# A change to a kernel

A Trainium2 kernel in raw Bass. Each change is traced through the code before it is run; then its result is given, and at the end why.

## The inputs

From the reference program:

~~~python
kernel_name = 'mk_macaron_d1_jaxref_r4_24a286'
~~~

The reference program's inputs, by name, type and shape:

~~~text
L0_attn_x: float32 [2, 2048, 256]
L0_attn_Wq: float32 [256, 256]
L0_attn_bq: float32 [256]
L0_attn_Wk: float32 [256, 256]
L0_attn_bk: float32 [256]
L0_attn_Wv: float32 [256, 256]
L0_attn_bv: float32 [256]
L0_attn_Wo: float32 [256, 256]
L0_attn_bo: float32 [256]
L0_ffn_gate_w: float32 [16, 256]
L0_ffn_Wg: float32 [16, 512, 256]
L0_ffn_Wu: float32 [16, 512, 256]
L0_ffn_Wd: float32 [16, 256, 512]
L0_ffn_Ws_g: float32 [512, 256]
L0_ffn_Ws_u: float32 [512, 256]
L0_ffn_Ws_d: float32 [256, 512]
~~~

## The kernel

This version passes the check below. Parts that the changes do not touch are left out, as marked.

~~~python
from contextlib import ExitStack
import numpy as np
B, S, D = 2, 2048, 256
N = B * S
P = 128
NT = N // P
TPB = S // P
NQ = NT // 4
E, F = 16, 512
CAP = S * 2 // E
H, HD = 16, 16
VW = HD + 1
DC = D // P
FC = F // P
ROW = D + E
WQ = 16
EPS = 1e-5
# ... lines 18 to 24 stand in the diff
BIASED = 62
TURNED = 16
NBITS = 30
# ... lines 28 to 32 left out
class Signal:
    def __init__(self, sem, by):
        self.sem, self.by, self.base, self.total = sem, by, 0, 0
    def part(self, ins, amount):
        ins.then_inc(self.sem, amount)
        self.total += amount
    def done(self, ins):
        self.part(ins, self.by)
    def bump(self, eng):
# ... lines 42 to 48 stand in the diff
class Steps:
    def __init__(self, sem, names):
        self.sem, self.names, self.K = sem, names, len(names)
        self.at = {n: k for k, n in enumerate(names)}
# ... lines 53 to 57 left out
    def wait(self, eng, name, i, d=0):
        v = self.value(name, i, d)
        if isinstance(v, int) and v <= 0:
            return
        eng.wait_ge(self.sem, v)
    def done(self, ins, name):
        assert self.names[self.next] == name, (self.names[self.next], name)
        self.next = (self.next + 1) % self.K
        ins.then_inc(self.sem, 1)
    def skip(self, eng, i, names):
        first = self.at[names[0]]
        v = i * self.K + first
        if v > 0:
            eng.wait_ge(self.sem, v)
# ... lines 72 to 74 left out
        eng.sem_inc(self.sem, len(names))
# ... lines 76 to 82 left out
class Program:
    def __init__(self, nc, ins, out):
        import concourse.bass as bass
        from concourse import mybir
        self.nc, self.bass, self.ins, self.out = nc, bass, ins, out
# ... lines 88 to 90 left out
        def dram(name, shape):
            return nc.dram_tensor(name, shape, self.f32, kind="Internal").ap()
        self.x1 = dram("x_after_ffn1", [N, D])
# ... lines 94 to 96 left out
        self.shift = dram("shift", [B * H, 2, S])
    def counter(self, name, by=1):
        if name not in self.signals:
            self.signals[name] = Signal(self.own.sem(name), by)
        return self.signals[name]
    def region(self, st, name, size):
        at = self.nc.sbuf_base + -self.nc.sbuf_base % 32
        st.sb(name, [P, size // 4])
        assert self.nc.sbuf_base == at + size
        return lambda n_, shape, dt, off=0: self.nc.alloc_sbuf_tensor_at(
            f"{name}_{n_}_{self.nc.next_id()}", shape, dt, offset=at + off)
    def settle(self, eng):
        eng.sem_inc(self.settled, 1)
    def scope(self):
        st = ExitStack()
        nc = self.nc
        tag = f"{nc.next_id()}_"
        st.sb = lambda name, shape, dt=self.f32: st.enter_context(nc.sbuf_tensor(tag + name, shape, dt))
        st.ps = lambda name, shape, dt=self.f32: st.enter_context(nc.psum_tensor(tag + name, shape, dt))
        st.sem = lambda name: st.enter_context(nc.semaphore(tag + name))
        st.steps = lambda name, names: Steps(st.sem(name), names)
# ... lines 118 to 120 left out
    def load_stack(self, eng, dst, a, b, head, sem):
        tab, ds = self.head_rows(a, b), self.bass.ds
        for lo, n in ((0, 2 * HD), (2 * HD, HD)) if a == 0 else ((0, HD), (HD, 2 * HD)):
            eng.dma_start(dst[lo:lo + n, :].bitcast(self.f32), tab[0:n, ds(head - b * H, 1), :]).then_inc(sem, 16)
# ... lines 125 to 128 left out
    def load_constants(self, st):
        nc, ALU = self.nc, self.ALU
        self.ident = st.sb("ident", [P, P])
        self.tri = st.sb("tri", [P, P], self.bf16)
        self.ones = st.sb("ones", [P, P], self.bf16)
        self.ones32 = st.sb("ones32", [P, P])
        G = P // WQ
        route = st.sb("route", [P, P + G + 8 + 1 + B * E + P])
# ... lines 137 to 141 left out
        self.same_expert = route[:, P + G + 9 + B * E:]
        self.bits = st.sb("bits", [P, NBITS], self.i32)
        self.powers = st.sb("powers", [P, NBITS])
# ... lines 145 to 154 stand in the diff
            s_in, s_id, s_gate, s_cast = self.own.sem("in"), self.own.sem("ident_in"), self.own.sem("gate_in"), self.own.sem("cast")
            @blk.sync
            def _(sp):
                def load_x(q):
                    self.counter(f"x{q}", 16).done(sp.dma_start(self.first_x[:, q, :, :], self.ins["x"].rearrange("(q t p) d -> q p t d", t=4, p=P)[q]))
                load_x(0)
                sp.dma_start(self.ident[:, :], self.ins["c_ident"]).then_inc(s_id, 16)
                sp.dma_start(raw[:, :], self.ins["c_masks"]).then_inc(s_in, 16)
                sp.dma_start(self.bits[:, :], self.ins["c_bits"]).then_inc(s_in, 16)
                sp.dma_start(gate[:, :, :], self.ins["gate_wT"].rearrange("(c p) e -> p c e", p=P)).then_inc(s_gate, 16)
                sp.dma_start(route[:, :], self.ins["c_route"]).then_inc(s_id, 16)
                for q in range(1, EARLY):
# ... lines 167 to 169 left out
            def _(g):
                for tt in range(TPB):
                    g.memset(self.tile_of[:, tt, :], float(tt))
            @blk.vector
            def _(dve):
                dve.memset(self.ones32[:, :], 1.0)
                dve.memset(self.eps[:, :], EPS)
                dve.memset(self.gate[:, :, :].bitcast(self.f32), 0.0).then_inc(s_cast, 1)
                dve.wait_ge(s_in, 32)
                for k, m in enumerate((self.tri, self.ones)):
                    dve.tensor_copy(m[:, :], raw[:, k * P:(k + 1) * P])
# ... lines 181 to 183 left out
                at = 3 * 2 * E
                dve.tensor_copy(self.gate[:, :, at:at + E], gate[:, :, :]).then_inc(s_cast, 1)
                dve.wait_ge(s_cast, 2)
# ... lines 187 to 193 stand in the diff
        KN = 6
        with self.scope() as t, nc.Block() as blk:
            KB = 1024
            region = lambda name, size: self.region(t, name, size)
            base = nc.sbuf_base + -nc.sbuf_base % 32
            assert base == self.stage_at
            weights_at = [region("weights0", 24 * KB)]
            raw = [t.sb("raw_g", [P, DC, F]), t.sb("raw_u", [P, DC, F])]
            columns_at = [region(f"columns{h}", 32 * KB) for h in range(2)]
            raw.append(t.sb("raw_d", [P, FC, D]))
            assert nc.sbuf_base == base + XQ_AT
            hidden_at = region("hidden", 32 * KB)
            weights_at.append(region("weights1", 24 * KB))
            XT = [columns_at[h]("XT", [P, J, DC, W], f32r) for h in range(2)]
            wts = [weights_at[k]("wts", [P, 6, DC * F], f32r) for k in range(2)]
            xn_all = weights_at[0]("xn", [P, KN, 4, D], f32)
            hT = [hidden_at(f"hT{h}", [P, 2, FC, W], f32r, 16 * KB * h) for h in range(2)]
            xq_all = hidden_at("xq", [P, J, 4, D], f32)
            gl, hf = t.sb("gl", [P, 2, W]), t.sb("hf", [P, 2, W])
            eo = t.sb("eo", [P, 2, 4, D])
# ... lines 214 to 218 left out
            st6, mv = t.sb("st6", [P, 2, 4, 6]), t.sb("mv", [P, 2, 4, 2])
            std, rstd, shift = (t.sb(n_, [P, 2, 4]) for n_ in ("std", "rstd", "shift"))
# ... lines 221 to 233 left out
            pG, pU = (lambda b: pGU[:, b, :]), (lambda b: pGU[:, 2 + b, :])
# ... lines 235 to 238 left out
            def xq(q):
                return held(q) if ready else (self.first_x if q < first else xq_all)[:, q, :, :]
            def xn(q):
# ... lines 242 to 249 left out
            s_x = [sig(f"x{q}", 16) for q in range(J)]
# ... lines 251 to 254 left out
            s_so = [sig(f"shared_out{k}", 16) for k in range(2)]
            s_rows = [sig(f"gathered{k}", 64) for k in range(2)]
            s_sc = [sig(f"scattered{k}", 64) for k in range(2)]
            s_lg, s_lgT = sig("pe_lg"), sig("act_lgT")
            s_LT, s_L, s_turned, s_T, s_G, s_U, s_D, s_tot, s_rpe = (sig("pe_" + n_) for n_ in
                ("LT", "L", "rows", "T", "G", "U", "D", "tot", "route"))
            s_std, s_xn, s_xh, s_ex, s_gelu, s_hh, s_wh = (sig("act_" + n_) for n_ in
                ("std", "xn", "xh", "ex", "gelu", "hh", "wh"))
            s_st6, s_mv, s_rstd, s_shift, s_xl, s_soft, s_rowed, s_mul, s_hl, s_ev, s_wl, s_wt, s_dif, s_cnt, s_v, s_go, s_hot, s_idx = (
# ... lines 264 to 270 left out
            TE = TPB * E
# ... lines 272 to 277 left out
            hi, lo = t.sb("hi", [P, B * TE], bf16), t.sb("lo", [P, B * TE], bf16)
# ... lines 279 to 405 left out
            tv, xv, ov = quads(self.table[:, 0:D]), quads(x), quads(out)
# ... lines 407 to 413 left out
            def _(sp):
                def load_x(q):
                    s_x[q].done(sp.dma_start(xq(q), xv[q]))
                def load_weight(e, w):
                    s_wl.wait(sp, 3 * (e - 1) + w + 1)
                    s_raw[w].done(sp.dma_start(raw[w][:, :, :], expert_src[w][e]))
                def load_residual(d):
                    s_so[d % 2].wait(sp, d // 2)
# ... lines 422 to 433 left out
                for w in range(3):
                    s_wls.wait(sp, w + 1)
                    s_raw[w].done(sp.dma_start(raw[w][:, :, :], expert_src[w][0]))
                with nc.allow_non_contiguous_dma(reason="64-byte rows"):
                    for b in range(B):
                        for j in range(4):
                            s_scores.part(sp.dma_start(self.table[:, D:ROW].rearrange("(b j t p) e -> b j p t e", b=B, t=4, p=P)[b][j],
# ... lines 441 to 444 left out
                    load_weight(1, w)
                for d in range(4, J):
                    load_residual(d)
# ... lines 448 to 457 stand in the diff
                    if q >= ready:
                        t_.wait_ge(*s_xn.at(q - ready + 1))
# ... lines 460 to 465 left out
                    for j in range(4):
                        for c in range(DC):
                            m = t_.transpose(pT(q, c)[:, j * P:(j + 1) * P], xn(q)[:, j, c * P:(c + 1) * P], self.ident[:, :])
                    s_LT.done(m)
                def logits(q):
                    t_.wait_ge(*s_xl.at(2 * (q + 1)))
                    b, r = q // 4, q % 4
                    for c in range(DC):
# ... lines 474 to 490 left out
                def gu(s, f, hook={}):
                    i = s - 1
                    n, k, col = 4 * i + f, slot(i), column(i)
                    if f == 0:
# ... lines 495 to 497 left out
                        else:
                            s_wl.wait(t_, 3 * (i - J) + 2)
# ... lines 500 to 509 left out
                def rows_down(d, q, c, to):
                    k = slot(d)
                    rows_ = slice(q * P, (q + 1) * P)
                    return self.product3(t_, to, hT[0][:, d % 2, c, rows_], hT[1][:, d % 2, c, rows_],
                                         weight(k, 2, 0)[:, c, :], weight(k, 2, 1)[:, c, :], c == 0, c == FC - 1)
                def down(s, h, hook={}):
                    d = s - 2
                    if h == 0:
# ... lines 518 to 520 left out
                        else:
                            s_wl.wait(t_, 3 * (d - J) + 3)
# ... lines 523 to 532 left out
                def last_down(d):
                    t_.wait_ge(*s_hl.at(4 * d + FC - 1))
                    s_wl.wait(t_, 3 * (d - J) + 3)
# ... lines 536 to 544 left out
                def turn(item, c):
                    if c == 0:
                        s_rows[item % 2].wait(t_, (item - J) // 2 + 1)
                    if item > J:
                        s_xl.wait(t_, 2 * (item - 1) + c + 1)
# ... lines 550 to 579 left out
                for s in range(J + 1, NI + 2):
                    if s <= NI:
                        gu(s, 0)
                        gu(s, 1)
                    if s < NI:
                        turn(s, 0)
                        turn(s, 1)
                    if s > NI:
                        last_down(NI - 1)
                    elif s > J + 1:
                        down(s, 0)
                        down(s, 1)
# ... lines 592 to 597 stand in the diff
                    n = q - ready
                    a.wait_ge(*s_mv.at(n + 1))
                    s_rstd.wait(a, n - 1)
                    s_std.done(a.activation(std[:, n % 2, :], mv[:, n % 2, :, 1], ACT.Sqrt, bias=self.eps[:, :]))
                def normalize(q):
                    n = q - ready
                    a.wait_ge(*s_shift.at(n + 1))
                    if ready:
# ... lines 606 to 609 left out
                    for j in range(4):
                        m = a.activation(xn(q)[:, j, :], xq(q)[:, j, :], ACT.Identity, bias=shift[:, n % 2, j:j + 1],
                                         scale=rstd[:, n % 2, j:j + 1])
                    s_xn.done(m)
                def columns(q):
                    a.wait_ge(*s_LT.at(q + 1))
                    for c in range(DC):
                        s_xh.done(a.activation(XT[0][:, q, c, :], pT(q, c), ACT.Copy))
                def gathered(item):
                    s_U.wait(a, 4 * (item - 1))
                    for c in range(DC):
                        s_T.wait(a, 2 * (item - J) + c + 1)
# ... lines 622 to 630 left out
                def hidden(s, f):
# ... lines 632 to 637 left out
                    if f == 0:
                        s_D.wait(a, 2 * (i - 1))
                    s_hh.done(a.activation(hT[0][:, i % 2, f, :], hf[:, f % 2, :], ACT.Copy))
                def split(item, w):
                    s_raw[w].wait(a, item - J + 2)
# ... lines 643 to 646 left out
                    elif w < 2:
                        s_U.wait(a, 4 * (item - 1))
                    else:
                        s_D.wait(a, 2 * (item - 1))
# ... lines 651 to 682 left out
                a.wait_ge(*s_xn.at(J - ready))
                for s in range(1, NI + 1):
                    if s == J + 1:
                        gathered(J)
                    if J < s < NI:
# ... lines 688 to 692 left out
                        split(J, s - 1)
                    if J < s < NI:
                        gathered(s)
# ... lines 696 to 701 stand in the diff
                    n = q - ready
                    if not ready:
                        v.wait_ge(*s_x[q].at(1))
                    s_mv.wait(v, n - 1)
                    for j in range(4):
                        m = v.bn_stats(st6[:, n % 2, j, :], xq(q)[:, j, :])
                    s_st6.done(m)
                    v.wait_ge(*s_st6.at(n + 1))
                    s_std.wait(v, n - 1)
                    s_shift.wait(v, n - 1)
                    self.settle(v)
                    for j in range(4):
                        m = v.bn_aggr(mv[:, n % 2, j, :], st6[:, n % 2, j, :])
                    s_mv.done(m)
                def scale(q):
                    n = q - ready
                    v.wait_ge(*s_std.at(n + 1))
                    s_xn.wait(v, n - 1)
                    s_rstd.done(v.reciprocal(rstd[:, n % 2, :], std[:, n % 2, :]))
                    v.wait_ge(*s_rstd.at(n + 1))
                    s_shift.done(v.scalar_tensor_tensor(shift[:, n % 2, :], mv[:, n % 2, :, 0], -1.0, rstd[:, n % 2, :],
                                                        ALU.mult, ALU.mult))
                def low_columns(q):
                    for c in range(DC):
                        v.wait_ge(*s_xh.at(2 * q + c + 1))
                        s_xl.done(v.tensor_tensor(XT[1][:, q, c, :], pT(q, c), XT[0][:, q, c, :].bitcast(f32), ALU.subtract))
# ... lines 728 to 775 left out
                def gathered(item):
                    for c in range(DC):
                        v.wait_ge(*s_xh.at(2 * item + c + 1))
                        s_xl.done(v.tensor_tensor(XT[1][:, column(item), c, :], turned(c),
                                                  XT[0][:, column(item), c, :].bitcast(f32), ALU.subtract))
                def evacuate(s, h):
                    d = s - 2
                    k = d % 2
                    if h == 0:
                        if d < J:
                            v.wait_ge(*s_res[k].at(d // 2 + 1))
                        else:
                            s_so[k].wait(v, J // 2)
                            s_sc[k].wait(v, (d - J) // 2)
                            s_wt.wait(v, d - J + 1)
                    v.wait_ge(*s_D.at(2 * d + h + 1))
# ... lines 792 to 798 left out
                def evacuate_last(d):
                    k = d % 2
                    s_sc[k].wait(v, (d - J) // 2)
# ... lines 802 to 806 left out
                def gate_weights(item):
                    s_ev.wait(v, 2 * (item - 1))
                    col = xr[:, item % 2, :, :].rearrange("p q w -> p w q")[:, D + item - J:D + item - J + 1, :]
                    s_wt.done(v.tensor_copy(wt[:, item % 2, :].unsqueeze(1), col))
                def split(item, w):
                    s_wh.wait(v, 3 * (item - J + 1) + w + 1)
# ... lines 813 to 881 left out
                for s in range(J + 1, NI + 2):
# ... lines 883 to 889 left out
                    if s < NI:
                        gathered(s)
                        split(s, 1)
                    if s > NI:
                        evacuate_last(NI - 1)
# ... lines 895 to 897 left out
                    if s < NI:
                        gate_weights(s)
                        split(s, 2)
                    if s <= NI:
                        mul(s, 2)
# ... lines 903 to 908 stand in the diff
                    k, e = item % 2, item - J
                    if e >= 2:
                        s_T.wait(g, 2 * (e - 1))
                        s_wt.wait(g, e - 1)
                    self.settle(g)
                    rows_ = idx[:, e, :, :].rearrange("p b h -> p (b h)")
                    for q in range(4):
                        s_rows[k].part(g.indirect_dma_start(xr[:, k, q, :], None, self.table[:, :],
                                                            bass.IndirectOffsetOnAxis(rows_[:, q:q + 1], 0)), 16)
                def scatter(item):
                    k, e = item % 2, item - J
                    if e == 0:
                        for n_ in range(2):
                            s_so[n_].wait(g, J // 2)
                    else:
                        s_sc[1 - k].wait(g, (e - 1) // 2 + 1)
                    rows_ = idx[:, e, :, :].rearrange("p b h -> p (b h)")
                    for q in range(4):
                        if item == NI - 1:
                            g.wait_ge(*s_evq.at(q + 1))
                            self.settle(g)
# ... lines 930 to 937 stand in the diff
                        s_wh.done(g.tensor_copy(weight(1, w, 0), raw[w][:, :, :]))
                    s_wh.wait(g, w + 1)
                    n = weight(1, w, 0).shape[1] // 2
                    for half in range(2):
                        part = slice(half * n, (half + 1) * n)
                        m = g.tensor_tensor(weight(1, w, 1)[:, part, :], raw[w][:, part, :], weight(1, w, 0)[:, part, :].bitcast(f32),
                                            ALU.subtract)
                    s_wls.done(m)
                for q in range(ready, J):
                    if ready:
                        split_shared(q - ready)
                    g.wait_ge(*s_xn.at(q - ready + 1))
                    if not ready and q >= KN:
                        s_stored[q % KN].wait(g, 1)
                    s_stored[ring(q)].done(g.dma_start(tv[q], xn(q)))
                    if not ready and 3 <= q <= 5:
# ... lines 954 to 966 left out
                for s in range(J + 1, NI + 2):
                    if J + 1 < s + 1 < NI and s > J:
# ... lines 969 to 971 left out
        for made in self.signals.values():
            made.base = made.total
    def projections(self, st, x):
        nc, ALU, ACT, bass, AX = self.nc, self.ALU, self.ACT, self.bass, self.AX
# ... lines 976 to 992 stand in the diff
            half = [both[:, :, h, :, :] for h in range(2)]
            squares = t.sb("squares", [P, 6, W], bf16)
            norm, top = t.sb("norm", [P, J // 2]), t.sb("top", [P, 1])
            best, prod = t.sb("best", [1, 2]), t.sb("prod", [1, 1])
            zero, warm = self.sq_at("zero", [B * H, 512], f32), t.sb("warm", [1, 1])
            pX = t.ps("pX", [P, DC, W])
            pQ = t.ps("pQ", [P, 3, W])
# ... lines 1000 to 1014 stand in the diff
            s_clear = self.s_clear
            xv = x.rearrange("(q t p) d -> q p t d", t=4, p=P)
            @blk.sync
# ... lines 1018 to 1024 stand in the diff
                        sp.wait_ge(*s_lo.at(n + 1))
                    else:
                        sp.wait_ge(*s_last.at(n - POOL_LOW + 1))
                    bb, cc = q // (J // B), q % (J // B)
# ... lines 1029 to 1036 stand in the diff
                        load(k + 1)
                    part = slice(k * W, (k + 1) * W)
                    s_trig[min(k, 1)].done(sp.dma_start(trig[:, :, part], self.ins["c_rope"][:, :, part]))
                sp.wait_ge(*s_clear.at(1))
                s_zero.done(sp.dma_start(self.shift.rearrange("h c (k s) -> h (c k) s", s=512),
                                         zero[:, :].unsqueeze(1).to_broadcast([B * H, 2 * S // 512, 512])))
                load(3)
                for q in range(J):
                    if q + 4 < J:
                        load(q + 4)
                    for half_ in range(2):
                        store(2 * q + half_)
                        if (q, half_) in HEAD_AFTER:
                            hh = HEAD_AFTER.index((q, half_))
                            sp.wait_ge(*s_clear.at(3))
                            sp.wait_ge(*s_zero.at(1))
# ... lines 1053 to 1055 left out
            def _(t_):
                def turn(q):
                    t_.wait_ge(*s_xn.at(q + 1))
                    for c in range(DC):
                        s_xl.wait(t_, 2 * (q - 1) + c + 1)
                        for j in range(4):
                            m = t_.transpose(pX[:, c, j * P:(j + 1) * P], xn[:, q % 2, j, c * P:(c + 1) * P], self.ident[:, :])
                        s_T.done(m)
# ... lines 1064 to 1070 stand in the diff
                        m = self.product3(t_, pQ[:, n % 3, :], w[0][:, c, cols], w[1][:, c, cols],
                                          xT[0][:, q % 2, c, :], xT[1][:, q % 2, c, :], c == 0, c == DC - 1)
# ... lines 1073 to 1079 stand in the diff
                            t_.matmul(pQ[:, 0, :], w[h][:, c, cols], xT[0][:, 0, c, :], start=(c, h) == (0, 0), stop=False)
                    for c in range(DC):
                        t_.wait_ge(*s_xl.at(c + 1))
                        m = t_.matmul(pQ[:, 0, :], w[0][:, c, cols], xT[1][:, 0, c, :], start=False, stop=c == DC - 1)
                    s_Q.done(m)
                def values(q):
                    for r in range(2):
                        s_ve.wait(t_, 2 * (q - 1) + r + 1)
                        for j in range(2):
                            tok = slice((2 * r + j) * P, (2 * r + j + 1) * P)
                            for c in range(DC):
                                m = self.product3(t_, pV[:, r, j, :], xT[0][:, q % 2, c, tok], xT[1][:, q % 2, c, tok],
                                                  w[0][:, c, 2 * D:], w[1][:, c, 2 * D:], c == 0, c == DC - 1)
                        s_V.done(m)
                def norms(q):
                    t_.wait_ge(*s_sq.at(4 * (q + 1)))
                    s_norm.wait(t_, q // 2)
                    for a_ in range(2):
                        at = 64 * a_ + 32 * (q % 2)
# ... lines 1099 to 1106 stand in the diff
                        m = t_.transpose(pX[:, c, j * P:(j + 1) * P], xn[:, 0, j, c * P:(c + 1) * P], self.ident[:, :])
                        if j == 3:
                            s_T.done(m)
# ... lines 1110 to 1123 left out
                norms(J - 1)
                t_.wait_ge(*s_top.at(1))
                s_tt.done(t_.transpose(pN[0:1, 0:P], top[:, :], self.ident[:, :]))
# ... lines 1127 to 1141 stand in the diff
                def columns(q):
                    s_V.wait(a, 2 * (q - 1))
                    for c in range(DC):
                        a.wait_ge(*s_T.at(2 * q + c + 1))
                        s_xh.done(a.activation(xT[0][:, q % 2, c, :], pX[:, c, :], ACT.Copy))
                def square(n):
                    a.wait_ge(*s_turn.at(n + 1))
                    s_N.wait(a, (n - 6) // 4 + 1)
                    a.wait_ge(*s_c.at(1))
                    s_sq.done(a.activation(squares[:, n % 6, :], pQ[:, n % 3, :], ACT.Square, bias=bias[:, n % 4:n % 4 + 1]))
                def high(n):
                    a.wait_ge(*(s_y.at(n + 1) if n < 2 * J - 1 else s_last_y.at(1)))
                    self.s_rows[n % KS].wait(a, n // KS)
                    s_hi.done(a.activation(half[0][:, n % KS, :, :], turns[n % 3][:, 0:2, :], ACT.Copy))
                def value(q):
                    for r in range(2):
                        a.wait_ge(*s_V.at(2 * q + r + 1))
                        dst = self.vres[:, 4 * q + 2 * r:4 * q + 2 * r + 2, 0:H * VW].rearrange("p t (h w) -> p t h w", w=VW)
                        a.wait_ge(*s_clear.at(2))
# ... lines 1161 to 1170 stand in the diff
                    square(4 * q + 1)
                    if q >= 1:
                        high(2 * q - 1)
                    if q + 2 < J:
                        deviation(q + 2)
                    if q + 1 < J:
                        columns(q + 1)
# ... lines 1178 to 1182 left out
                    value(q)
                high(2 * J - 1)
                a.activation(warm[:, :], self.eps[0:1, :], ACT.Exp)
# ... lines 1186 to 1211 stand in the diff
                    for c in range(DC):
                        v.wait_ge(*s_xh.at(2 * q + c + 1))
                        s_xl.done(v.tensor_tensor(xT[1][:, q % 2, c, :], pX[:, c, :], xT[0][:, q % 2, c, :].bitcast(f32), ALU.subtract))
                def rotate(n):
                    q, u, k = n // 4, n % 2, n // 2 % 3
                    v.wait_ge(*s_Q.at(n + 1))
                    v.wait_ge(*s_c.at(1))
                    if n < 4 * (S // W):
                        v.wait_ge(*(s_trig[1].at(S // W - 1) if q else s_trig[0].at(1)))
                    s_lo.wait(v, n // 2 - 2)
                    at = (q % (J // B)) * W
                    for to, cs in ((u, 0), (3 - u, 1)):
                        m = v.scalar_tensor_tensor(turns[k][:, to, :], pQ[:, n % 3, :], bias[:, n % 4:n % 4 + 1],
                                                   trig[:, cs, at:at + W], ALU.add, ALU.mult)
                    s_turn.done(m)
                def largest(q):
                    v.wait_ge(*s_N.at(q + 1))
                    s_norm.done(v.tensor_reduce(norm[:, q // 2:q // 2 + 1], pN[:, :], AX.X, ALU.max))
                s_set.done(v.memset(head_of[:, :], 0.0))
# ... lines 1231 to 1241 stand in the diff
                    if q + 2 < J:
                        statistics(q + 2)
                        scale(q + 2)
                    if q + 1 < J:
                        low_columns(q + 1)
# ... lines 1247 to 1250 left out
                def low(n):
                    v.wait_ge(*s_hi.at(n + 1))
                    s_last.done(v.tensor_tensor(half[1][:, n % KS, :, :], turns[n % 3][:, 0:2, :],
                                                half[0][:, n % KS, :, :].bitcast(f32), ALU.subtract))
                k = (2 * J - 1) % 3
                s_turn.wait(v, 4 * J)
                v.tensor_tensor(turns[k][:, 0, :], turns[k][:, 0, :], turns[k][:, 2, :], ALU.subtract)
                s_last_y.done(v.tensor_tensor(turns[k][:, 1, :], turns[k][:, 1, :], turns[k][:, 3, :], ALU.add))
# ... lines 1259 to 1264 left out
                s_flag.done(v.tensor_reduce(best[:, :], pN[0:1, 0:P].rearrange("p (a h) -> p a h", a=2), AX.X, ALU.max))
                v.wait_ge(*s_flag.at(1))
                s_flag.done(v.tensor_tensor(prod[:, :], best[:, 0:1], best[:, 1:2], ALU.mult))
                v.wait_ge(*s_flag.at(2))
                s_flag.done(v.tensor_scalar(self.unsafe[:, :], prod[:, :], SAFE_NORMS, None, ALU.is_gt))
                low(POOL_LOW + 2)
# ... lines 1271 to 1280 stand in the diff
                s_clear.done(g.memset(heads[:, :, :, HD:HD + 1], 1.0))
                s_clear.done(g.memset(self.sk[:, 0, :, :].bitcast(f32), 1.0))
                def turned(n):
                    k = n % 3
                    g.wait_ge(*s_turn.at(2 * (n + 1)))
                    g.tensor_tensor(turns[k][:, 0, :], turns[k][:, 0, :], turns[k][:, 2, :], ALU.subtract)
                    s_y.done(g.tensor_tensor(turns[k][:, 1, :], turns[k][:, 1, :], turns[k][:, 3, :], ALU.add))
                def low(n):
                    g.wait_ge(*s_hi.at(n + 1))
                    s_lo.done(g.tensor_tensor(half[1][:, n % KS, :, :], turns[n % 3][:, 0:2, :],
                                              half[0][:, n % KS, :, :].bitcast(f32), ALU.subtract))
# ... lines 1292 to 1295 left out
    def load_projection_weights(self, sp):
        s_w = self.counter("proj_w", 16)
        s_w.done(sp.dma_start(self.qkv_raw[:, :, 0:2 * D], self.ins["WqkT"].rearrange("(c p) f -> p c f", p=P)))
        s_w.done(sp.dma_start(self.qkv_raw[:, :, 2 * D:], self.ins["WvT"].rearrange("(c p) f -> p c f", p=P)))
    def exact_shift(self):
        nc, ALU, ACT, bass, AX = self.nc, self.ALU, self.ACT, self.bass, self.AX
        KR, NEG = 3 * HD, -1e30
        OFF = S - P
        with self.scope() as t, nc.Block() as blk:
# ... lines 1305 to 1316 left out
            s_ld, s_st, s_go = self.own.sem("load"), self.own.sem("store"), self.own.sem("go")
            s_mask, s_ident, s_again = self.own.sem("mask"), self.own.sem("ident"), self.own.sem("again")
# ... lines 1319 to 1328 left out
            def _(sp):
                def run(sp):
# ... lines 1331 to 1334 left out
                    def head(b, h):
# ... lines 1336 to 1338 left out
                        dve_h.wait(sp, "lo", h)
# ... lines 1340 to 1343 left out
                    for h in range(4):
                        sp.dma_start(self.shift_rows(0, h), self.shift[h]).then_inc(s_again, 16)
# ... lines 1346 to 1348 left out
            def _(g):
# ... lines 1350 to 1356 left out
            def _(v):
# ... lines 1358 to 1381 left out
            def _(t_):
                def run(t_):
                    t_.wait_ge(s_mask, 2)
                    t_.wait_ge(s_ident, 1)
                    def head(b, h):
                        with t_.Fori(0, TPB) as q:
                            dve_t.wait(t_, "query", h * TPB + q)
# ... lines 1389 to 1394 left out
                        dve_t.wait(t_, "max", h * TPB + (TPB - 1))
# ... lines 1396 to 1398 left out
    def load_head(self, sp, g, hh, cols, loaded):
        k, pair, base = g % 2, hh // 2, 64 * (hh % 2)
# ... lines 1401 to 1411 left out
        at = 64 * (hh % 2) + 3 * HD
# ... lines 1413 to 1415 left out
    def attention(self, x, out):
        nc, ALU, ACT, bass = self.nc, self.ALU, self.ACT, self.bass
        f32, f32r, sig = self.f32, self.f32r, self.counter
# ... lines 1419 to 1424 left out
        with self.scope() as t, nc.Block() as blk:
# ... lines 1426 to 1432 left out
            st6, mv = t.sb("st6", [P, 4, 6]), t.sb("mv", [P, 4, 2])
            var, half_var, root, square, shift = (t.sb(n_, [P, 4]) for n_ in ("var", "half_var", "root", "square", "shift"))
            seed = t.sb("seed", [P, 4], self.i32)
            wo = [t.sb(f"wo{h}", [P, DC, D], f32r) for h in range(2)]
            bias, bias_v = t.sb("bias", [P, D]), t.sb("bias_v", [P, DC])
            turned_at = self.region(t, "turned", 4 * 1024)
            yT = [turned_at(f"yT{h}", [P, 512], f32r, 2048 * h) for h in range(2)]
            raw = turned_at("raw", [P, DC, D], f32)
# ... lines 1441 to 1476 left out
            first = {j: min(n for n, i_ in enumerate(items) if i_[0] == j) for j in range(len(blocks))}
# ... lines 1478 to 1544 left out
            s_w, s_b = sig("attn_w", 16), sig("attn_bias", 16)
# ... lines 1546 to 1554 left out
            s_copy, s_rs, s_y, s_yq, s_free, s_yT, s_wh, s_xb = (sig("attn_dve_" + n_) for n_ in
# ... lines 1556 to 1560 left out
            def _(sp):
# ... lines 1562 to 1604 left out
            def _(t_):
# ... lines 1606 to 1659 left out
                def project(m_, c, r):
                    t_.wait_ge(*s_wh.at(2))
                    k, n_ = split_no[m_, c], place[m_, c, r]
# ... lines 1663 to 1666 left out
                    else:
                        s_free.wait(t_, n_)
# ... lines 1669 to 1689 left out
            def _(a):
# ... lines 1691 to 1704 left out
            def _(g):
# ... lines 1706 to 1718 left out
            def _(v):
                blocks_of = lambda a_: a_.rearrange("p (k d) -> p k d", d=2 * HD)
                flat = lambda a_: a_.rearrange("p k d -> p (k d)")
                def turn(j, part=slice(0, 512)):
                    v.wait_ge(*s_O.at(final[j] + 1))
                    s_y.wait(v, j)
# ... lines 1725 to 1739 left out
                def split(m, c, part=slice(0, 512), again=0):
# ... lines 1741 to 1744 left out
                    v.wait_ge(*s_y.at(last_of(m, c) + 1 + again))
# ... lines 1746 to 1756 left out
                def add(m, c, r):
# ... lines 1758 to 1769 left out
                def statistics(m):
                    v.wait_ge(*s_free.at(place[m, 1, 1] + 1))
                    for j in range(4):
                        i = v.bn_stats(st6[:, j, :], mine_of(m)[:, j, :])
                    link(i)
                    self.settle(v)
                    for j in range(4):
                        i = v.bn_aggr(mv[:, j, :], st6[:, j, :])
                    link(i)
# ... lines 1779 to 1793 left out
                for n in range(NW):
# ... lines 1795 to 1800 left out
                    if n == 60:
                        v.wait_ge(*s_w.at(1))
                        s_wh.done(v.tensor_copy(wo[0][:, :, :], raw[:, :, :]))
                        v.wait_ge(*s_wh.at(1))
# ... lines 1805 to 1825 left out
    def attn(self, x, out):
        sig = self.counter
        with self.scope() as st:
            assert nc_at(self.nc) == self.stage_at
            self.sq_at, self.sk_at = (self.region(st, n_, 32 * 1024) for n_ in ("sq", "sk"))
            self.sq = self.sq_at("rows", [P, 2, 2, S], self.f32r)
            self.sk = self.sk_at("rows", [P, 2, 2, S], self.f32r)
            self.s_clear = sig("pool_clear")
            self.vres = st.sb("vres", [P, NT, H * VW + 16])
            self.rows_at = self.region(st, "rows", 32 * 1024)
            assert nc_at(self.nc) == self.stage_at + XQ_AT + 32 * 1024
            self.unsafe = st.sb("unsafe", [1, 1], self.i32)
# ... lines 1838 to 1840 left out
            self.projections(st, x)
            self.exact_shift()
            self.attention(x, out)
def build(nc, ins, out):
    prog = Program(nc, ins, out)
# ... lines 1846 to 1852 stand in the diff
    a = {k: np.asarray(v) for k, v in inputs.items()}
    p = np.arange(P)
    same = (p[:, None] % E == p[None, :] % E) & (p[:, None] // (P // B) == p[None, :] // (P // B))
    masks = np.concatenate([p[:, None] <= p[None, :], np.ones((P, P))], 1).astype(np.float32)
# ... lines 1857 to 1864 left out
    by_half = lambda w: w.reshape(H, 2, HF, -1).transpose(1, 2, 0, 3).reshape(D, -1)
# ... lines 1866 to 1883 left out
def kernel(**inputs):
# ... lines 1885 to 1889 left out
    ins = {n: nc.dram_tensor(n, a.shape, mybir.dt.from_np(a.dtype), kind="ExternalInput").ap()
# ... lines 1891 to 1895 left out
~~~

## The check

Each version is built for the chip and then run in the instruction-level simulator with its race detector on. The run must end, and the outputs must be finite and agree with the reference within bounds. A version can fail by a data race, a semaphore race, a deadlock, NaN or inf, wrong values, a read of memory that it has not written, or a refusal by the build. The simulator fills memory that was never written with NaN and refuses most reads of bytes that still belong to an earlier tile. The race detector takes semaphore waits and drains, with what follows from them, as order. Queue order serves between TensorE's matmuls and transposes, except in the row-tile case below; on another engine it does not order a compute instruction's write after an earlier compute instruction's read, whatever the distance. It also counts as data races, when nothing orders them, two engines on one PSUM bank and 32-partition quadrant, reads included; two matmuls from different row tiles of one tiling mode into one bank and quadrant; and two Pool instructions in which different Q7 cores both read or both write the same 16 partitions, the cores being counted from each operand's start partition. A wait on an engine's compute instruction covers its earlier compute instructions. Most reads of SBUF or PSUM bytes last written under another tensor's name are refused, padding included.

## Change 1, to the kernel above

~~~diff
--- before.py
+++ after.py
@@ -18,7 +18,8 @@
 SAFE_NORMS = 14000.0
 XQ_AT = 100 * 1024
 EARLY = 2
-WARM = 32
+WARM = 64
+LEAD_AT = 16 * 1024
 QKV_AT = 216 * 1024
 AHEAD, READY = 4, 5
 LOADS = 30
@@ -42,7 +43,7 @@
         eng.sem_inc(self.sem, self.by)
         self.total += self.by
     def at(self, n):
-        return self.sem, self.base + n * self.by
+        return self.sem, self.base + int(n * self.by)
     def wait(self, eng, n):
         if n > 0:
             eng.wait_ge(*self.at(n))
@@ -145,10 +146,14 @@
         self.gate = st.sb("gate", [P, DC, 7 * 2 * E], self.f32r)
         self.eps = st.sb("eps", [P, 1])
         self.tile_of = st.sb("tile_of", [P, TPB, E], self.bf16)
+        self.lead = st.sb("lead", [P, 2, 4])
         self.settled = st.sem("settled")
         self.stage_at = nc.sbuf_base + -nc.sbuf_base % 32
         self.first_x = nc.alloc_sbuf_tensor_at("first_x", [P, EARLY, 4, D], self.f32, offset=self.stage_at + XQ_AT)
         self.xn_ahead = nc.alloc_sbuf_tensor_at("xn_ahead", [P, AHEAD, 4, D], self.f32, offset=self.stage_at)
+        self.lead_w = [nc.alloc_sbuf_tensor_at(f"lead_w{h}", [P, DC, 3 * D], self.f32r, offset=self.stage_at + LEAD_AT + h * DC * 3 * D * 4)
+                       for h in range(2)]
+        self.lead_x = nc.alloc_sbuf_tensor_at("lead_x", [P, 4, D], self.f32, offset=self.stage_at + LEAD_AT + 2 * DC * 3 * D * 4)
         self.qkv_raw = nc.alloc_sbuf_tensor_at("qkv_raw", [P, DC, 3 * D], self.f32, offset=QKV_AT)
         with self.scope() as t, nc.Block() as blk:
             raw, gate = t.sb("raw", [P, 2 * P]), t.sb("gate_raw", [P, DC, E])
@@ -187,7 +192,7 @@
                 dve.tensor_tensor(self.gate[:, :, at + E:at + 2 * E], gate[:, :, :], self.gate[:, :, at:at + E].bitcast(self.f32),
                                   ALU.subtract).then_inc(s_cast, 1)
                 dve.wait_ge(s_cast, 3)
-    def ffn(self, x, out, first=0, ready=0, following=None):
+    def ffn(self, x, out, first=0, ready=0, lead=False):
         nc, ALU, ACT, AX, bass = self.nc, self.ALU, self.ACT, self.AX, self.bass
         f32, f32r, bf16 = self.f32, self.f32r, self.bf16
         J, NI, W = NQ, NQ + E, 4 * P
@@ -448,10 +453,15 @@
                 for e in range(2, E):
                     for w in range(3):
                         load_weight(e, w)
-                if following:
-                    following(sp)
+                if lead:
+                    self.load_projection_weights(sp)
+                    s_wl.wait(sp, 3 * E)
+                    for k in range(2):
+                        s_so[k].wait(sp, J // 2 + 1)
+                    self.counter("proj_x_first", 16).done(sp.dma_start(self.lead_x[:, :, :], ov[0]))
                 for k in range(2):
-                    s_sc[k].wait(sp, E // 2)
+                    s_sc[k].wait(sp, E // 2 - k / 2)
+                    s_so[k].wait(sp, J // 2 + 1)
             @blk.tensor
             def _(t_):
                 def turn_x(q):
@@ -592,6 +602,10 @@
                     if s <= NI:
                         gu(s, 2)
                         gu(s, 3)
+                if lead:
+                    for _ in range(WARM):
+                        t_.matmul(pG(0)[:, 0:TPB * E], self.ones[:, :], self.tile_of[:, :, :].rearrange("p t e -> p (t e)"),
+                                  start=True, stop=True)
             @blk.scalar
             def _(a):
                 def deviation(q):
@@ -696,6 +710,13 @@
                         split(s, 2)
                     hidden(s, 2)
                     hidden(s, 3)
+                if lead:
+                    s_D.wait(a, 2 * (NI - 1))
+                    s_wl.wait(a, 3 * E)
+                    self.counter("proj_w", 16).wait(a, 2)
+                    s_wh.done(a.activation(self.lead_w[0][:, :, :], self.qkv_raw[:, :, :], ACT.Copy))
+                    s_mv.wait(a, J + 1)
+                    s_std.done(a.activation(std[:, J % 2, :], mv[:, J % 2, :, 1], ACT.Sqrt, bias=self.eps[:, :]))
             @blk.vector
             def _(v):
                 def statistics(q):
@@ -903,6 +924,27 @@
                         mul(s, 3)
                         low(s, 2)
                         low(s, 3)
+                if lead:
+                    s_wh.wait(v, 3 * E + 1)
+                    s_wl.done(v.tensor_tensor(self.lead_w[1][:, :, :], self.qkv_raw[:, :, :], self.lead_w[0][:, :, :].bitcast(f32),
+                                              ALU.subtract))
+                    self.counter("proj_x_first", 16).wait(v, 1)
+                    s_mv.wait(v, J)
+                    for j in range(4):
+                        m = v.bn_stats(st6[:, J % 2, j, :], self.lead_x[:, j, :])
+                    s_st6.done(m)
+                    s_st6.wait(v, J + 1)
+                    s_std.wait(v, J)
+                    self.settle(v)
+                    for j in range(4):
+                        m = v.bn_aggr(mv[:, J % 2, j, :], st6[:, J % 2, j, :])
+                    s_mv.done(m)
+                    s_std.wait(v, J + 1)
+                    s_rstd.done(v.reciprocal(self.lead[:, 0, :], std[:, J % 2, :]))
+                    s_rstd.wait(v, J + 1)
+                    s_shift.done(v.scalar_tensor_tensor(self.lead[:, 1, :], mv[:, J % 2, :, 0], -1.0, self.lead[:, 0, :],
+                                                        ALU.mult, ALU.mult))
+                    s_shift.wait(v, J + 1)
             @blk.gpsimd
             def _(g):
                 def gather(item):
@@ -930,8 +972,12 @@
                         elif q % 2 == 0:
                             g.wait_ge(*s_ev.at(2 * item + q // 2 + 1))
                             self.settle(g)
-                        s_sc[k].part(g.indirect_dma_start(out, bass.IndirectOffsetOnAxis(rows_[:, q:q + 1], 0), eo[:, k, q, :],
-                                                          None, compute_op=ALU.add), 16)
+                        sent = g.indirect_dma_start(out, bass.IndirectOffsetOnAxis(rows_[:, q:q + 1], 0), eo[:, k, q, :],
+                                                    None, compute_op=ALU.add)
+                        if item == NI - 1 and q < 2:
+                            s_so[q].done(sent)
+                        else:
+                            s_sc[k].part(sent, 16)
                 def split_shared(w):
                     if ready:
                         s_raw[w].wait(g, 1)
@@ -976,17 +1022,19 @@
         f32, f32r, bf16, sig = self.f32, self.f32r, self.bf16, self.counter
         J, W, KS = NQ, 4 * P, ROWS_RING
         with self.scope() as t, nc.Block() as blk:
-            w = [t.sb(f"w{h}", [P, DC, 3 * D], f32r) for h in range(2)]
-            raw = self.qkv_raw
+            w = self.lead_w
             trig = t.sb("trig", [P, 2, S])
             bias = t.sb("bias", [P, 4])
             head_of = t.sb("head_of", [P, 32], bf16)
-            xq = t.sb("xq", [P, 3, 4, D])
+            xq_ring = t.sb("xq", [P, 2, 4, D])
+            xq = lambda q: xq_ring[:, q % 3 - 1, :, :] if q % 3 else self.lead_x[:, :, :]
             xn = t.sb("xn", [P, 2, 4, D])
             st6, mv = t.sb("st6", [P, 2, 4, 6]), t.sb("mv", [P, 2, 4, 2])
             std, rstd, shift = (t.sb(n_, [P, 2, 4]) for n_ in ("std", "rstd", "shift"))
+            rstd_of = lambda q: rstd[:, q % 2, :] if q else self.lead[:, 0, :]
+            shift_of = lambda q: shift[:, q % 2, :] if q else self.lead[:, 1, :]
             xT = [self.sk_at(f"xT{h}", [P, 2, DC, W], f32r, (16 + 8 * h) * 1024) for h in range(2)]
-            turn_pair = self.sq_at("turns", [P, 2, 4, W], f32, 16 * 1024)
+            turn_pair = t.sb("turn_pair", [P, 2, 4, W])
             turn_last = t.sb("turns", [P, 4, W])
             turns = [turn_pair[:, 0, :, :], turn_pair[:, 1, :, :], turn_last[:, :, :]]
             both = self.rows_at("halves", [P, KS, 2, 2, W], f32r)
@@ -1000,15 +1048,14 @@
             pV = t.ps("pV", [P, 2, 2, D])
             pN = t.ps("pN", [P, W])
             s_x = [sig(f"proj_x{k}", 16) for k in range(3)]
-            s_w, s_c, s_zero = sig("proj_w", 16), sig("proj_const", 16), sig("proj_zero", 16)
+            s_c, s_zero = sig("proj_const", 16), sig("proj_zero", 16)
             s_n0 = sig("proj_act_first")
-            s_x0 = [sig(f"proj_x_first{j}", 16) for j in range(2)]
             s_trig = [sig("proj_trig_first", 16), sig("proj_trig", 16)]
             s_T, s_Q, s_V, s_N, s_tt = (sig("proj_pe_" + n_) for n_ in ("T", "Q", "V", "N", "top"))
             s_std, s_xn, s_xh, s_sq, s_hi, s_ve = (sig("proj_act_" + n_) for n_ in ("std", "xn", "xh", "sq", "hi", "v"))
             s_set, s_st6, s_mv, s_rstd, s_shift, s_xl, s_turn, s_norm, s_top, s_flag = (
                 sig("proj_dve_" + n_) for n_ in ("set", "stats", "mv", "rstd", "shift", "xl", "turn", "norm", "top", "flag"))
-            s_wh, s_wl, s_y, s_lo = (sig("proj_pool_" + n_) for n_ in ("wh", "wl", "y", "lo"))
+            s_y, s_lo = (sig("proj_pool_" + n_) for n_ in ("y", "lo"))
             s_last, s_last_y = sig("proj_dve_lo"), sig("proj_dve_y")
             POOL_LOW = 2 * J - 3
             HEAD_AFTER = ((4, 0), (4, 1), (5, 0), (5, 1))
@@ -1018,7 +1065,7 @@
             def _(sp):
                 def load(q):
                     s_xn.wait(sp, q - 2)
-                    s_x[q % 3].done(sp.dma_start(xq[:, q % 3, :, :], xv[q]))
+                    s_x[q % 3].done(sp.dma_start(xq(q), xv[q]))
                 def store(n):
                     q, a_ = n // 2, n % 2
                     if n < POOL_LOW:
@@ -1029,8 +1076,6 @@
                     dst = self.qk[a_].rearrange("(b n p) s -> b p n s", n=4, b=B)[bb]
                     from_ = both[:, n % KS, :, :, :].rearrange("p h u w -> p (h u) w").bitcast(f32)
                     self.s_rows[n % KS].done(sp.dma_start(dst[:, :, cc * W:(cc + 1) * W], from_))
-                for j in range(2):
-                    s_x0[j].done(sp.dma_start(xq[:, 0, 2 * j:2 * j + 2, :], xv[0][:, 2 * j:2 * j + 2, :]))
                 s_c.done(sp.dma_start(bias[:, :], self.ins["b_rows"]))
                 for k in range(S // W):
                     if k < 2:
@@ -1064,7 +1109,6 @@
                 def rows(n):
                     q, k = n // 4, n % 4
                     t_.wait_ge(*s_xl.at(2 * (q + 1)))
-                    t_.wait_ge(*s_wl.at(1))
                     s_sq.wait(t_, n - 2)
                     for c in range(DC):
                         cols = slice(k * P, (k + 1) * P)
@@ -1073,7 +1117,6 @@
                     s_Q.done(m)
                 def first_rows():
                     cols = slice(0, P)
-                    t_.wait_ge(*s_wl.at(1))
                     for c in range(DC):
                         t_.wait_ge(*s_xh.at(c + 1))
                         for h in range(2):
@@ -1099,8 +1142,6 @@
                         for u in range(2):
                             m = t_.matmul(pN[at:at + 32, :], head_of[:, :], squares[:, (4 * q + 2 * a_ + u) % 6, :], start=u == 0, stop=u == 1)
                     s_N.done(m)
-                for _ in range(WARM):
-                    t_.matmul(pN[:, 0:TPB * E], self.ones[:, :], self.tile_of[:, :, :].rearrange("p t e -> p (t e)"), start=True, stop=True)
                 for j in range(4):
                     t_.wait_ge(*(s_n0.at(j + 1) if j < 3 else s_xn.at(1)))
                     for c in range(DC):
@@ -1127,15 +1168,15 @@
             @blk.scalar
             def _(a):
                 def deviation(q):
-                    a.wait_ge(*s_mv.at(q + 1))
-                    s_rstd.wait(a, q - 1)
+                    a.wait_ge(*s_mv.at(q))
+                    s_rstd.wait(a, q - 2)
                     s_std.done(a.activation(std[:, q % 2, :], mv[:, q % 2, :, 1], ACT.Sqrt, bias=self.eps[:, :]))
                 def normalize(q):
-                    a.wait_ge(*s_shift.at(q + 1))
+                    s_shift.wait(a, q)
                     s_T.wait(a, 2 * (q - 1))
                     for j in range(4):
-                        m = a.activation(xn[:, q % 2, j, :], xq[:, q % 3, j, :], ACT.Identity, bias=shift[:, q % 2, j:j + 1],
-                                         scale=rstd[:, q % 2, j:j + 1])
+                        m = a.activation(xn[:, q % 2, j, :], xq(q)[:, j, :], ACT.Identity, bias=shift_of(q)[:, j:j + 1],
+                                         scale=rstd_of(q)[:, j:j + 1])
                         if q == 0 and j < 3:
                             s_n0.done(m)
                     s_xn.done(m)
@@ -1161,10 +1202,9 @@
                         for j in range(2):
                             m = a.activation(dst[:, j, :, 0:HD], pV[:, r, j, :].rearrange("p (h w) -> p h w", w=HD), ACT.Copy)
                         s_ve.done(m)
-                deviation(0)
                 normalize(0)
+                columns(0)
                 deviation(1)
-                columns(0)
                 normalize(1)
                 for q in range(J):
                     square(4 * q)
@@ -1186,26 +1226,23 @@
             @blk.vector
             def _(v):
                 def statistics(q):
-                    if q > 0:
-                        s_x[q % 3].wait(v, q // 3 + (q % 3 > 0))
-                    s_mv.wait(v, q - 1)
+                    s_x[q % 3].wait(v, q // 3 + (q % 3 > 0))
+                    s_mv.wait(v, q - 2)
                     for j in range(4):
-                        if q == 0:
-                            v.wait_ge(*s_x0[j // 2].at(1))
-                        m = v.bn_stats(st6[:, q % 2, j, :], xq[:, q % 3, j, :])
+                        m = v.bn_stats(st6[:, q % 2, j, :], xq(q)[:, j, :])
                     s_st6.done(m)
-                    v.wait_ge(*s_st6.at(q + 1))
-                    s_std.wait(v, q - 1)
-                    s_shift.wait(v, q - 1)
+                    v.wait_ge(*s_st6.at(q))
+                    s_std.wait(v, q - 2)
+                    s_shift.wait(v, q - 2)
                     self.settle(v)
                     for j in range(4):
                         m = v.bn_aggr(mv[:, q % 2, j, :], st6[:, q % 2, j, :])
                     s_mv.done(m)
                 def scale(q):
-                    v.wait_ge(*s_std.at(q + 1))
+                    v.wait_ge(*s_std.at(q))
                     s_xn.wait(v, q - 1)
                     s_rstd.done(v.reciprocal(rstd[:, q % 2, :], std[:, q % 2, :]))
-                    v.wait_ge(*s_rstd.at(q + 1))
+                    v.wait_ge(*s_rstd.at(q))
                     s_shift.done(v.scalar_tensor_tensor(shift[:, q % 2, :], mv[:, q % 2, :, 0], -1.0, rstd[:, q % 2, :],
                                                         ALU.mult, ALU.mult))
                 def low_columns(q):
@@ -1231,11 +1268,9 @@
                 v.wait_ge(*s_set.at(1))
                 with nc.allow_low_precision(reason="zeros and ones"):
                     s_set.done(v.tensor_reduce(head_of[:, 0:H], self.ident[:, :].rearrange("p (w h) -> p h w", h=H), AX.X, ALU.add))
-                statistics(0)
-                scale(0)
+                low_columns(0)
                 statistics(1)
                 scale(1)
-                low_columns(0)
                 for q in range(J):
                     rotate(4 * q)
                     rotate(4 * q + 1)
@@ -1271,10 +1306,6 @@
                 v.wait_ge(*s_flag.at(3))
             @blk.gpsimd
             def _(g):
-                g.wait_ge(*s_w.at(0))
-                s_wh.done(g.tensor_copy(w[0][:, :, :], raw[:, :, :]))
-                g.wait_ge(*s_wh.at(1))
-                s_wl.done(g.tensor_tensor(w[1][:, :, :], raw[:, :, :], w[0][:, :, :].bitcast(f32), ALU.subtract))
                 s_clear.done(g.memset(zero[:, :], 0.0))
                 g.memset(self.vres[:, :, H * VW:], 0.0)
                 heads = self.vres[:, :, 0:H * VW].rearrange("p t (h w) -> p t h w", w=VW)
@@ -1846,7 +1877,7 @@
     with prog.scope() as st:
         prog.own, prog.signals = st, {}
         prog.load_constants(st)
-        prog.ffn(ins["x"], prog.x1, first=EARLY, following=prog.load_projection_weights)
+        prog.ffn(ins["x"], prog.x1, first=EARLY, lead=True)
         prog.attn(prog.x1, prog.x2)
         prog.ffn(prog.x2, out, ready=READY)
 def layout(inputs):
~~~

### Trace

1. Hunks in order.
 - Constants: `WARM` 32 to 64, new `LEAD_AT` 16 KiB.
 - `Signal.at` takes `int(n * self.by)`.
 - Constants block: `lead` [P,2,4]; fixed-address `lead_w[0..1]`, `lead_x`.
 - `ffn` gets `lead` in place of `following`. SP: weight load, waits on `s_wl` and `s_so`, load of `ov[0]` into `lead_x`, new final waits.
 - PE: 64 warm matmuls into `pG(0)`.
 - ACT: copy `qkv_raw` to `lead_w[0]` (`s_wh`), one Sqrt (`s_std`).
 - DVE: `lead_w[1]` (`s_wl`), statistics of `lead_x`, `lead`.
 - Pool: the last scatter's q=0,1 count on `s_so[q]`.
 - `projections`: `w`, quad 0 and its statistics come from the lead tensors; `turn_pair` gets its own space; the Pool split, the `s_wl` waits and the `s_x0` loads go; stat counts shift by one.
 - `build`: first `ffn` with `lead=True`.

2. Sizes. N=4096, NT=32, J=NQ=8, E=16, NI=24. One `lead_w` is 2*768*4 = 6144 bytes. From `stage_at`: `lead_w[0]` 16..22 KiB, `lead_w[1]` 22..28, `lead_x` 28..32. In `ffn`: `weights0` 0..24, `raw_g` 24..28, `raw_u` 28..32. So the new tensors lie over the end of weight slot 0 and over both raw buffers.

3. Scatter counts. Item 23 has k=1. `s_sc[1]` gets 7*64 + 2*16 = 480, and `E // 2 - k / 2` = 7.5 gives int(480.0) = 480. `s_sc[0]` gets 512. `s_so[k]` gets 4+1 = 5 units, 80. Can the fifth unit meet an old wait for 64? `scatter(J)` waits `s_so[n_].wait(g, J // 2)` on both before any scatter, so the fifth comes strictly later. Counts agree.

4. Does the load of `ov[0]` see finished rows? `rows_` is "(b h)" with CAP=256, so q=0,1 are batch 0 and q=2,3 batch 1. `ov[0]` holds tokens 0..511, batch 0. Item 22 is complete through `s_sc[1 - k].wait(g, (e - 1) // 2 + 1)` before item 23 is sent, and both q=0 and q=1 are waited at 5 units. The printed indices leave batch 1's two scatters on other rows.

5. May ACT overwrite slot 0? `split` for an item waits `s_D` 2*(item-1), so slots alternate every two items. The shared weights use slot 1 (`weight(1, w, 0)`) while expert 0 is split alongside them, which points to slot 0 for even e and slot 1 for item 23. `slot` itself is left out. `s_D.wait(a, 2 * (NI - 1))` = 46 covers the down products through item 22. `s_wl.wait(a, 3 * E)` = 48 covers DVE's last read of each raw buffer; SP waits the same before filling `lead_x`. `self.counter("proj_w", 16).wait(a, 2)` is 32, both weight DMAs. ACT's side is ordered.

6. Does DVE wait for ACT's copy? ACT writes `lead_w[0]` with `s_wh.done(a.activation(self.lead_w[0]...))`. DVE then does `s_wh.wait(v, 3 * E + 1)`, i.e. 49, and reads `qkv_raw` and `lead_w[0]`. The question is which count the lead copy carries.
 - The shared split: `s_wh.wait(g, w + 1)` waits on counts 1..3 on `s_wh`, so three shared increments come first. Under `ready` Pool makes them in `split_shared`; for this call the producer stands in a left-out line, but the wait is the same.
 - Expert splits on DVE: `s_wh.wait(v, 3 * (item - J + 1) + w + 1)`. Item 8: 4, 5, 6. Item 15: 25, 26, 27. Item 23: 49, 50, 51.
 - The passing kernel therefore reaches at least 51 before anything this change adds. The lead copy makes count 52.
 The value 49 is that of item 23, w=0, which DVE already waited in `split(23, 0)`. The new wait adds nothing.

7. Can another path order it? Before the lead code, DVE's last work is `evacuate_last(NI - 1)`, which depends on PE's `last_down(23)`. PE waits `s_hl` and `s_wl` there, neither made by ACT's lead copy. The lead copy is ACT's own later instruction, after `hidden(24, 3)`; earlier ACT counts do not cover it. The waits that could order it, `proj_x_first` and `s_std.wait(v, J + 1)`, stand after DVE's `tensor_tensor`, and the first depends on SP alone. Nothing orders ACT's write of 16..22 KiB before DVE's read. DVE also has no printed wait on `proj_w`, so its read of `qkv_raw` against the two SP DMAs lacks an order too. The Trainium skill, in its architecture overview, says that engines run independently and that unsynchronised access to the same memory is a real hazard.

8. What shows in a run? ACT's copy needs only item 22's down, while DVE first evacuates item 23, so the copy would probably have landed and the values may even be right. If DVE came first it would read bytes last written as `wts`. The missing order holds on either timing, so the race detector has a case regardless.

9. Remaining places.
 - DVE's write of `lead_w[1]`, 22..28 KiB, follows its own evacuation of item 23 and its raw reads; `s_wl` becomes 49, after all waits for 48.
 - Statistics: `s_mv.wait(v, J)`, `s_std.wait(v, J)` and the J+1 waits form a chain that ends with ACT's Sqrt; ACT's `s_mv.wait(a, J + 1)` is met by DVE, and DVE does not need ACT before that. No cycle.
 - `projections`: `xq(q)` is `lead_x` for q=0,3,6, ring slots 0 and 1 otherwise. `s_mv.at(q)` for q=1 is the first aggregate there; `s_shift.wait(a, q)` skips q=0, whose values are complete at the block's end through `s_shift.wait(v, J + 1)`.
 - Space in `projections`: minus 12 KiB (`w`) minus 4 KiB (`xq`) plus 16 KiB (`turn_pair`) is net zero, with 32 bytes for `lead`.
 - `lead_*` lie in the upper 16 KiB of `sq`; `zero` is 2 KiB at its start. The removed `s_wl` waits in PE are replaced by the block boundary.
 - Warm matmuls write `pG(0)` after `last_down`, whose `s_hl` wait follows all consumption of item 23's gate product as far as printed.

10. Weighing. The one firm fault is step 6: the DVE wait is three counts short because the shared split's three increments precede the experts' 48. It holds on every schedule and precedes everything in `projections`. A refusal for stale bytes would need DVE to overtake ACT, which timing makes unlikely. The forecast is a data race between ACT's write of `lead_w[0]` and DVE's read of it.

Verdict before the run: it fails with a data race (chance of passing: 4 in 100).

### Result

The version failed with a data race.

~~~text
RaceCondition: Single-core race (core 0)
READ(qkv_raw_55) without proper synchronization with prior op WRITE(qkv_raw_55) that updates 49_proj_w to 16, but this READ only waited on 49_proj_w >= 0. The prior op is SDMA packets on HWDGE queue of SP (qSPDynamicHW) engines 0,1,2,3,4,5,6,7,8,9,10,11,12,13,14,15 (#80 on engine 0).
Prior Instruction I-269 :  SP DMACopy out=[dt.float32@qkv_raw_55_set:[[1536, 128], [768, 2], [1, 512]]] in=[dt.float32@WqkT_set:[[512, 128], [65536, 2], [1, 512]]] queue=qSPDynamicHW mode=Copy oob_is_err=True cce_op=AluOpType.bypass single_packet=False ant_dge_precooked=True  update:S[49_proj_w]+=16
Current Instruction I-5966 : DVE TensorTensor wait:S[49_act_wh]>=49 out=[dt.float32r@lead_w1_53_set:[[1536, 128], [1, 1536]]] in=[dt.float32@qkv_raw_55_set:[[1536, 128], [1, 1536]], dt.float32@lead_w0_52_set:[[1536, 128], [1, 1536]]] op=AluOpType.subtract  update:S[49_dve_wl]++1
~~~

## Trying a fix

Step 6 found this fault. I-5966 is DVE's subtract, whose `49_act_wh>=49` is three short; I-269, SP's first load, raises `49_proj_w` to 16. Waiting for 3 + 48 + 1 = 52 takes in ACT's copy, hence its `proj_w` wait for 32.

~~~diff
--- before.py
+++ after.py
@@ -926,5 +926,5 @@
                         low(s, 3)
                 if lead:
-                    s_wh.wait(v, 3 * E + 1)
+                    s_wh.wait(v, 3 * E + 4)
                     s_wl.done(v.tensor_tensor(self.lead_w[1][:, :, :], self.qkv_raw[:, :, :], self.lead_w[0][:, :, :].bitcast(f32),
                                               ALU.subtract))
~~~

Count 52 belongs to ACT's lead copy, so DVE's reads of `lead_w[0]` and `qkv_raw` follow that copy and both weight loads. ACT waits only for 46 downs, 48 `s_wl` and the loads, all earlier than DVE's lead code, so no cycle arises. Space is unchanged. The count of three shared increments likely holds, though their producer is left out. A second fault may hide in the overlaid `lead_x` or in `projections`; its printed counts agree. Chance of passing: 80 in 100.

The patched version passed the check.

The run confirms that 52 closes both reads, `qkv_raw` through ACT's wait for both loads and `lead_w[0]` through its copy; it does not show the patched version on a chip. The patch cures the fault and adds only order that the data needs; no part of the change is given up. The three shared increments have a left-out producer, but `split`'s `3 * (item - J + 1) + w + 1` bears them out.

## Why change 1 failed

The deciding rule is that a read must be ordered after its producer has completed, by semaphore waits or drains and what follows from them; here a wait that covers the producer's own increment, or a chain of waits that leads back to it, serves, and the order that the producer itself waited for then carries over. Before the change Pool made both halves, after `s_w.at(0)`, whose base already held both loads, and with its own `s_wh.at(1)` between copy and subtract. A chip is exposed too: the Trainium skill says in its DMA page that only the full increment shows landed data. How often it would go wrong is not run.

The trace in hindsight. The forecast was right, and step 6 decided it. The message names the `qkv_raw` pair, which step 7 found; step 10 put the `lead_w[0]` pair forward, open by the same wait.

Step 5, "alternate every two items", is false: two slots alternate with each item and are reused after two. Step 7, "depends on SP alone", is false: SP first waits on `s_wl` and `s_so`. Step 8, "needs only item 22's down", is false: the printed code also makes ACT wait for `s_wl` at 48 and `proj_w` at 32 before the copy. Step 9, "after all waits for 48", is false: in the failing version nothing printed held DVE's 49th increment until SP and ACT had passed those waits. That is harmless, since the 49th comes after the 48 that they count; the patched version orders it after ACT's wait as well. Step 9, "a chain that ends with ACT's Sqrt", is false: DVE's reciprocal and shift, with their own waits for J+1, come after the Sqrt. Step 9, "DVE does not need ACT before that", is false: DVE first waits on ACT's counts in `s_wh` and `s_std`. ACT makes those counts before its `s_mv` wait, in the patched version too, so there is still no cycle.

To carry over. When a consumer waits on a shared counter for a newly appended producer, recount every earlier increment, the shared-weight ones included, and check that this wait, or another one, also carries the DMA order behind the data it reads.
